# A change to a kernel

A Trainium2 kernel in raw Bass. Each change is traced through the code before it is run; then its result is given, and at the end why.

## The inputs

From the reference program:

~~~python
kernel_name = 'mk_early_fusion_d1_tok_img1024_r4_aae693'
~~~

The reference program's inputs, by name, type and shape:

~~~text
x: float32 [64, 3, 96, 96]
txt: float32 [64, 77, 256]
L0_tok_W: float32 [256, 768]
L0_tok_b: float32 [256]
L0_tok_cls_token: float32 [1, 1, 256]
L0_tok_pos_enc: float32 [1, 37, 256]
L0_attn_W_in: float32 [256, 1024]
L0_attn_conv_w: float32 [512, 4]
L0_attn_conv_b: float32 [512]
L0_attn_W_x: float32 [512, 48]
L0_attn_W_dt: float32 [16, 512]
L0_attn_b_dt: float32 [512]
L0_attn_A_log: float32 [512, 16]
L0_attn_D: float32 [512]
L0_attn_W_out: float32 [512, 256]
L0_ffn_index_b: int32 [512]
L0_ffn_index_t: int32 [512]
L0_ffn_sw1: float32 [128, 256]
L0_ffn_sb1: float32 [128]
L0_ffn_sw2: float32 [128, 256]
L0_ffn_sb2: float32 [128]
L0_ffn_sw3: float32 [256, 128]
L0_ffn_sb3: float32 [256]
L0_ffn_s_ln_g: float32 [128]
L0_ffn_s_ln_b: float32 [128]
L0_ffn_sg_w: float32 [1, 256]
L0_ffn_sg_b: float32 [1]
L0_ffn_eg_w: float32 [8, 256]
L0_ffn_eg_b: float32 [8]
L0_ffn_exp_bias: float32 [8]
L0_ffn_ew1: float32 [8, 128, 256]
L0_ffn_eb1: float32 [8, 128]
L0_ffn_ew2: float32 [8, 128, 256]
L0_ffn_eb2: float32 [8, 128]
L0_ffn_ew3: float32 [8, 256, 128]
L0_ffn_eb3: float32 [8, 256]
L0_ffn_sel_ln_g: float32 [128]
L0_ffn_sel_ln_b: float32 [128]
~~~

## The kernel

This version passes the check below. Parts that the changes do not touch are left out, as marked.

~~~python
from contextlib import ExitStack
import concourse.bass as bass
from concourse import mybir
ALU = mybir.AluOpType
ACT = mybir.ActivationFunctionType
AX = mybir.AxisListType
F32 = mybir.dt.float32
I32 = mybir.dt.int32
P = 128
EPS = 1e-5
BIG = 1e30
A_TOP = -1e-26
ON_POOL = (1, 4, 6, 9, 11, 13)
def fusion_kernel(nc, x_patches, txt_t, tok_w, tok_b, cls_t, pos_t, w_in, conv_w, conv_b, w_x, w_dt, b_dt,
                  a_log, d_skip, w_out, index_b, index_t, sw1, sb1, sw2, sb2, sw3, sb3, s_ln_g, s_ln_b,
                  gate_w, sg_b, eg_b, exp_bias, ew1, eb1, ew2, eb2, ew3, eb3, sel_ln_g, sel_ln_b, out):
    GROUPS, _, FK, IMG2 = x_patches.shape
    SEQ = 2
    IMG = IMG2 // SEQ
    TXT = txt_t.shape[-1]
    T = 1 + IMG + TXT
    TOK = SEQ * T
    DM = out.shape[2]
    DC = DM // P
    DI = d_skip.shape[0] * d_skip.shape[1]
    CH = DI // P
    NQ = 4
    DQ = P // NQ
    J = P // DQ
    NI = a_log.shape[3]
    NS = NQ * NI
    UNITS = CH * NI
    UNIT = J * TOK
    TAPS = conv_w.shape[2]
    PAD = TAPS - 1
    R = w_dt.shape[0]
    H = sw3.shape[0]
    BATCH = GROUPS * SEQ
    ROWS = BATCH * T
    XRING, SLOTS, HRING = 8, 2, 4
# ... lines 41 to 43 left out
    E = gate_w.shape[2] - 1
    ON_DVE = tuple(k for k in range(UNITS) if k not in ON_POOL)
    N_DVE, N_POOL = len(ON_DVE), len(ON_POOL)
    bc_scratch = nc.dram_tensor("bc_scratch", (2, 2 * NS, TOK), F32, kind="Internal").ap()
    u_scratch = nc.dram_tensor("u_scratch", (2, J, DQ, 2 * TOK), F32, kind="Internal").ap()
# ... lines 49 to 53 left out
    with ExitStack() as whole:
        def sem(name):
            return whole.enter_context(nc.semaphore(name))
        def sb_in(stack, name, shape, dt=F32):
            return stack.enter_context(nc.sbuf_tensor(name, shape, dt))
        psum = whole.enter_context(nc.psum_tensor("psum", [P, 8, 512], F32))
        raw = sb_in(whole, "raw", [P, 2, MT], I32)
        pos_f = sb_in(whole, "pos_f", [P, 2, MT])
        tmp_f = sb_in(whole, "tmp_f", [P, 2, MT])
        ok_f = sb_in(whole, "ok_f", [P, 2, MT])
        row_f = sb_in(whole, "row_f", [P, MT])
        to_f = sb_in(whole, "to_f", [P, MT])
        row_i = sb_in(whole, "row_i", [P, MT], I32)
        to_i = sb_in(whole, "to_i", [P, MT], I32)
        idx_in = sem("idx_in")
        idx_step = sem("idx_step")
        IDX_STEPS = 15
        with ExitStack() as ctx:
            def sb(name, shape, dt=F32):
                return sb_in(ctx, name, shape, dt)
            tokw = sb("tokw", [P, FK, DM])
            tokb = sb("tokb", [P, DC])
            cls = sb("cls", [P, DC])
            pos = sb("pos", [P, DC, 1 + IMG])
            win = sb("win", [P, DC, 2 * DI])
            cw = sb("cw", [P, CH, TAPS])
            cb = sb("cb", [P, CH])
            conv_d = sb("conv_d", [P, CH, TAPS + 1, P])
            ones = sb("ones", [P, TOK])
            wx = sb("wx", [P, CH, 2 * NS + R])
            wdt = sb("wdt", [64, DI])
            a_neg = sb("a_neg", [P, CH, J, NI])
            dsk = sb("dsk", [P, CH])
            skip_w = sb("skip_w", [P, CH, P])
            wout = sb("wout", [P, CH, DM])
            w12 = sb("w12", [P, DC, 2 * H])
            b12 = sb("b12", [P, 2 * H])
            w3 = sb("w3", [P, DM])
            b3 = sb("b3", [P, DM])
            lng = sb("lng", [P, 1])
            lnb = sb("lnb", [P, 1])
            ident = sb("ident", [P, P])
            fold = sb("fold", [P, DQ])
            mean_w = sb("mean_w", [P, P])
            cent_d = sb("cent_d", [P, P])
            neg_mean = sb("neg_mean", [P, P])
            xp = sb("xp", [P, FK, IMG2])
            h0 = sb("h0", [P, HRING, DC, TOK])
# ... lines 102 to 111 left out
            dbl = sb("dbl", [64, TOK])
# ... lines 113 to 120 left out
            h2 = sb("h2", [P, 2, SEQ, DM])
# ... lines 122 to 136 left out
            cent_h = xr[:, 0, 2, 0:P]
            lnb_row = xr[:, 0, 3, 0:P]
            gw3 = xr[:, 1].rearrange("p j t -> p (j t)")[:, 0:DM]
# ... lines 140 to 146 left out
            f3_ps = psum[0:T, AB, 0:SEQ * DM].rearrange("p (s d) -> p s d", s=SEQ)
            h2_ps = psum[0:T, AB, 0:SEQ * DM].rearrange("p (s d) -> p s d", s=SEQ)
            f12_ps = psum[0:T, AB, 0:SEQ * 2 * H].rearrange("p (s d) -> p s d", s=SEQ)
            vt_ps = psum[:, AB, 0:TOK].rearrange("p (s t) -> p s t", s=SEQ)
            dbl_ps = psum[0:2 * NS + R, BB, 0:TOK]
            x2t_ps = psum[:, BB, 0:DC * TOK].rearrange("p (c s t) -> p c s t", c=DC, s=SEQ)
            tok_ps = psum[:, CB, 0:DC * IMG2].rearrange("p (c t) -> p c t", c=DC)
            var_ps = psum[:, CB, 0:TOK]
            rstd_ps = psum[:, CB, TOK:2 * TOK]
            def x_bank(half):
# ... lines 157 to 162 stand in the diff
            const_act = sem("const_act")
            const_pe = sem("const_pe")
            const_ev = sem("const_ev")
            bias_in = sem("bias_in")
            xp_in = sem("xp_in")
            txt_in = sem("txt_in")
            tok_mm = sem("tok_mm")
            img_done = sem("img_done")
# ... lines 171 to 198 left out
            delta_out_s = (sem("delta_out_lo"), sem("delta_out_hi"))
# ... lines 200 to 222 left out
            mv3_done = sem("mv3_done")
            lv3_done = sem("lv3_done")
            rs3_done = sem("rs3_done")
            vs_done = sem("vs_done")
            vt_mm = sem("vt_mm")
            vt_ev = sem("vt_ev")
# ... lines 229 to 259 stand in the diff
                else:
                    e.wait_ge(c_dve, N_DVE * i + ON_DVE.index(k) + 1)
            with nc.Block() as block:
                @block.sync
                def _(sp):
                    def load_patches(g):
                        sp.dma_start(xp[:], x_patches[g]).then_inc(xp_in, 16)
                    def load_text(g, r):
                        for s in range(SEQ):
                            sp.dma_start(h0[:, r, :, s * T + 1 + IMG:(s + 1) * T], txt_t[g, :, :, s]).then_inc(txt_in, 16)
                    def keep_u(half):
                        rows = u_scratch[half].rearrange("j d x -> (j d) x")
                        sp.dma_start(rows, u[:, 2 * half:2 * half + 2].rearrange("p c t -> p (c t)")).then_inc(u_out_s[half], 16)
                    def delta_rows(half):
                        return delta_scratch[half].rearrange("j d (z t) -> (j d) z t", t=T)
                    def keep_delta(half):
                        sp.dma_start(delta_rows(half)[:, :, 1:],
                                     delta[:, 2 * half:2 * half + 2].rearrange("p c (s t) -> p (c s) t", s=SEQ)[:, :, 1:]
                                     ).then_inc(delta_out_s[half], 16)
                    def spread(scratch, dst, half, done):
                        rows = scratch[half].rearrange("j d x -> d j x")
                        for q in range(NQ):
                            sp.dma_start(dst[q * DQ:(q + 1) * DQ, half].rearrange("p j c t -> p j (c t)"),
                                         rows).then_inc(done[half], 16)
                    def spread_half(g, half):
                        need(sp, dbu_done, UNITS * (g - 1) + UNITS // 2 * (half + 1))
                        need(sp, exp_done, UNITS * (g - 1) + UNITS // 2 * (half + 1))
                        sp.wait_ge(u_out_s[half], 16 * (g + 1))
                        spread(u_scratch, u4, half, u_in)
                        sp.wait_ge(delta_out_s[half], 16 * (g + 2))
                        spread(delta_scratch, delta4, half, delta_in)
                    def rows_out(buf, p, lo, done):
                        for q in range(NQ):
                            rows = bc_scratch[p, lo + q * NI:lo + (q + 1) * NI].rearrange("n t -> (n t)")
                            sp.dma_start(buf[q * DQ:(q + 1) * DQ, p].rearrange("p n t -> p (n t)"),
                                         rows.partition_broadcast(DQ)).then_inc(done, 16)
                    def body(i, r):
                        p = (r + 1) % 2
                        if runs(i + 3):
                            sp.wait_ge(tok_mm, i + 3)
                            load_patches(i + 3)
                        if runs(i + 1):
                            sp.wait_ge(dbl_ev, i + 2)
                            sp.dma_start(bc_scratch[p], dbl[0:2 * NS, :]).then_inc(bc_out, 16)
                            sp.wait_ge(bc_out, 16 * (i + 2))
                            rows_out(bbc, p, 0, b_in)
                            rows_out(cbc, p, NS, c_in)
                            for half in range(2):
                                sp.wait_ge(delta_done, 2 * i + 3 + half)
                                keep_delta(half)
                            for half in range(2):
                                sp.wait_ge(u_done, 2 * i + 3 + half)
                                keep_u(half)
                            spread_half(i + 1, 0)
                        if runs(i + 3):
                            need(sp, h2_mm, i)
                            sp.wait_ge(cent_mm, i + 3)
                            load_text(i + 3, (r + 3) % HRING)
                        if runs(i - 3):
                            sp.wait_ge(o_done, i - 2)
                            sp.dma_start(out_groups[i - 3], ob[0:T]).then_inc(out_out, 16)
                        if runs(i - 1):
                            sp.wait_ge(h2_ev, i)
# ... lines 323 to 334 stand in the diff
                                     delta[:, 2 * half:2 * half + 2].rearrange("p c t -> p (c t)")).then_inc(delta_out_s[half], 16)
                    over_steps(sp, body)
                    sp.wait_ge(h2_out, 16 * GROUPS)
                    sp.wait_ge(out_out, 16 * GROUPS)
                @block.tensor
                def _(pe):
                    def project(p, bank, at):
                        for c in range(2):
                            for k in range(DC):
                                mm = pe.matmul(bank[:, c], win[:, k, at + c * P:at + (c + 1) * P], xh[:, p, k],
                                               start=(k == 0), stop=(k == DC - 1))
                        return mm
                    def tokens(g):
                        pe.wait_ge(xp_in, 16 * (g + 1))
                        need(pe, xs_done, 2 * g)
                        for c in range(DC):
                            for k in range(FK):
                                mm = pe.matmul(tok_ps[:, c], tokw[:, k, c * P:(c + 1) * P], xp[:, k],
                                               start=(k == 0), stop=(k == FK - 1))
                        mm.then_inc(tok_mm, 1)
                    def center(g, r):
                        pe.wait_ge(img_done, g + 1)
                        pe.wait_ge(txt_in, 16 * SEQ * (g + 1))
                        for c in range(DC):
                            for k in range(DC):
                                mm = pe.matmul(pair(CB)[:, c], (cent_d if c == k else neg_mean)[:], h0[:, r, k],
                                               start=(k == 0), stop=(k == DC - 1))
                        mm.then_inc(cent_mm, 1)
                    def var(g):
                        pe.wait_ge(sq_done, g + 1)
                        for k in range(DC):
                            mm = pe.matmul(var_ps, mean_w[:], sq[:, k], start=(k == 0), stop=(k == DC - 1))
                        mm.then_inc(var_mm, 1)
                    def proj_x(g, p, half):
                        if half == 0:
                            pe.wait_ge(xh_done, g + 1)
                        elif runs(g - 4):
                            pe.wait_ge(x2t_ev, g - 3)
                        else:
                            need(pe, delta_done, 2 * g)
                        project(p, x_bank(half), 2 * half * P).then_inc(xi_mm, 1)
                    def convolve(g, half):
                        pe.wait_ge(xi_ev, 2 * g + 1 + half)
                        if half == 1:
                            pe.wait_ge(xs_done, 2 * g + 1)
                        for c in range(2):
                            at = 2 * half + c
                            for t in range(TAPS):
                                pe.matmul(pair(CB)[:, c].rearrange("p (s t) -> p s t", s=SEQ), conv_d[:, at, t],
                                          xi[:, at, :, t:t + T], start=(t == 0), stop=False)
                            mm = pe.matmul(pair(CB)[:, c], conv_d[:, at, TAPS], ones[:], start=False, stop=True)
                        mm.then_inc(conv_mm, 1)
                    def proj_z(g, p, half):
                        if half == 1:
                            pe.wait_ge(sz_done, 2 * g + 1)
                        elif runs(g + 1):
                            pe.wait_ge(xi_ev, 2 * g + 4)
                        else:
# ... lines 393 to 398 stand in the diff
                        else:
                            pe.wait_ge(xi_ev, 2)
                        for c in range(CH):
                            mm = pe.matmul(dbl_ps, wx[:, c], xs[:, p, c], start=(c == 0), stop=(c == CH - 1))
                        mm.then_inc(dbl_mm, 1)
                    def proj_delta(g):
# ... lines 405 to 428 left out
                    def out_proj(g, r):
                        pe.wait_ge(y_done, CH // 2 * (g + 1))
# ... lines 431 to 442 left out
                    def h2_turn(g):
# ... lines 444 to 446 left out
                        elif runs(g + 2):
                            pe.wait_ge(sz_done, 2 * GROUPS)
# ... lines 449 to 454 left out
                    def ffn_in(g):
# ... lines 456 to 460 left out
                        for s in range(SEQ):
                            for k in range(DC):
                                pe.matmul(f12_ps[:, s], x2t[:, k, s], w12[:, k], start=(k == 0), stop=False)
                            mm = pe.matmul(f12_ps[:, s], ones[0:1, 0:T], b12[0:1], start=False, stop=True)
                        mm.then_inc(f12_mm, 1)
                    def v_turn(g):
                        pe.wait_ge(vs_done, g + 1)
                        if runs(g + 4):
                            pe.wait_ge(delta_done, 2 * g + 9)
                        for s in range(SEQ):
# ... lines 471 to 476 stand in the diff
                            mm = pe.matmul(f3_ps[:, s], vt[:, s], w3[:], start=False, stop=True)
                        mm.then_inc(f3_mm, 1)
                    def body(i, r):
                        p = r % 2
                        for k in range(UNITS):
                            if runs(i):
                                reduce_states(i, r, k)
                            if k == 0 and runs(i + 2):
                                tokens(i + 2)
                            if k == 1 and runs(i + 1):
                                proj_bcdt(i + 1, 1 - p)
                            if k == 1 and runs(i + 2):
                                center(i + 2, (r + 2) % HRING)
                            if k == 7 and runs(i - 3):
                                v_turn(i - 3)
                            if k == 8 and runs(i - 3):
                                ffn_out(i - 3, 1 - p)
                            if k == 3 and runs(i + 1):
                                proj_delta(i + 1)
                            if k == 7 and runs(i + 2):
                                var(i + 2)
                            if k == 9 and runs(i - 1):
                                out_proj(i - 1, (r - 1) % HRING)
                            if k == 6 and runs(i - 2):
                                h2_turn(i - 2)
                            if k == 9 and runs(i + 2):
                                proj_x(i + 2, p, 0)
                            if k == 9 and runs(i + 2):
                                proj_x(i + 2, p, 1)
                            if k == 11 and runs(i - 2):
                                ffn_in(i - 2)
                            if k == 11 and runs(i + 2):
                                convolve(i + 2, 0)
                            if k == 13 and runs(i + 1):
                                proj_z(i + 1, 1 - p, 0)
                            if k == 14 and runs(i + 2):
# ... lines 513 to 530 stand in the diff
                        c, n, v = k // NI, k % NI, UNITS * i + k
                        if k == 0:
                            act.wait_ge(delta_in[0], 16 * NQ * (i + 1))
                        if k == UNITS // 2:
                            act.wait_ge(delta_in[1], 16 * NQ * (i + 1))
                        back = (k - SLOTS) % UNITS
# ... lines 537 to 545 left out
                    def center_out(g, p):
                        act.wait_ge(cent_mm, g + 1)
                        nc.scalar.activation(xh[:, p], pair(CB), ACT.Copy).then_inc(cent_done, 1)
                    def square(g):
                        nc.scalar.activation(sq[:], pair(CB), ACT.Square).then_inc(sq_done, 1)
                    def rstd_out(g):
                        act.wait_ge(var_mm, g + 1)
                        nc.scalar.activation(lnv[:], var_ps, ACT.Ln, bias=eps[:, 0:1]).then_inc(lnv_done, 1)
                        act.wait_ge(lnv_done, g + 1)
                        nc.scalar.activation(rstd_ps, lnv[:], ACT.Exp, scale=-0.5).then_inc(rstd_done, 1)
                    def x_out(g, half):
                        act.wait_ge(xi_mm, 2 * g + 1 + half)
                        need(act, conv_mm, 2 * g - 1 + half)
                        nc.scalar.activation(xi[:, 2 * half:2 * half + 2, :, PAD:],
                                             x_bank(half).rearrange("p c (s t) -> p c s t", s=SEQ), ACT.Copy).then_inc(xi_ev, 1)
                    def x_gate(g, half):
                        act.wait_ge(conv_mm, 2 * g + 1 + half)
                        need(act, delta_done, 2 * g)
                        nc.scalar.activation(x_tanh[:, 2 * half:2 * half + 2], pair(CB), ACT.Tanh).then_inc(xt_done, 1)
# ... lines 565 to 567 left out
                    def dbl_copy(g):
                        act.wait_ge(dbl_mm, g + 1)
                        need(act, bc_out, 16 * g)
                        nc.scalar.activation(dbl[0:2 * NS + R, :], dbl_ps, ACT.Copy).then_inc(dbl_ev, 1)
# ... lines 572 to 575 left out
                    def softplus_exp(g):
                        act.wait_ge(abs_done, 2 * g + 2)
                        nc.scalar.activation(soft[:], soft[:], ACT.Exp, scale=-1.0).then_inc(spe_done, 1)
# ... lines 579 to 620 left out
                    def body(i, r):
                        p = r % 2
                        for k in range(UNITS):
# ... lines 624 to 656 left out
                            if k == 12 and runs(i + 2):
                                x_out(i + 2, 0)
                            if k == 13 and runs(i + 2):
                                x_out(i + 2, 1)
                            if k == 13 and runs(i - 2):
                                ffn_tanh(i - 2)
                            if k == 14 and runs(i + 2):
                                x_gate(i + 2, 0)
                            if k == 13 and runs(i - 1):
                                ln2_rstd(i - 1)
                            if k == 14 and runs(i - 1):
# ... lines 668 to 682 stand in the diff
                        v = UNITS * i + k
                        dve.wait_ge(exp_done, v + 1)
                        dve.wait_ge(dbu_done, v + 1)
                        x = xr[:, k % XRING].rearrange("p j t -> p (j t)")
                        nc.vector.tensor_tensor_scan(x if k in ON_POOL else slot(k), slot(k), x, 0.0,
                                                     ALU.mult, ALU.add).then_inc(scan_done, 1)
                    def times_c(i, p, k):
                        if k in ON_POOL:
                            return
                        if k == ON_DVE[0]:
                            dve.wait_ge(c_in, 16 * NQ * (i + 1))
                        dve.wait_ge(scan_done, UNITS * i + k + 1)
                        nc.vector.tensor_tensor(xr[:, k % XRING], slot(k).rearrange("p (j t) -> p j t", j=J),
                                                cbc[:, p, k % NI].unsqueeze(1).to_broadcast([P, J, TOK]),
                                                ALU.mult).then_inc(c_dve, 1)
                    def y_out(g, p, half):
                        dve.wait_ge(red_mm, UNITS * g + 2 * NI * (half + 1))
                        need(dve, h2_mm, g - 1)
                        nc.vector.tensor_tensor(y[:, p, 2 * half:2 * half + 2], pair(YB), sz[:, p, 2 * half:2 * half + 2],
                                                ALU.mult).then_inc(y_done, 1)
                    def image_tokens(g, r):
                        dve.wait_ge(tok_mm, g + 1)
                        nc.vector.tensor_tensor(
                            h0[:, r].rearrange("p c (s t) -> p c s t", s=SEQ)[:, :, :, 1:1 + IMG],
                            tok_ps.rearrange("p c (s t) -> p c s t", s=SEQ),
                            pos[:, :, 1:].unsqueeze(2).to_broadcast([P, DC, SEQ, IMG]), ALU.add).then_inc(img_done, 1)
                    def normalize(g, p):
                        dve.wait_ge(rstd_done, g + 1)
                        dve.wait_ge(cent_done, g + 1)
                        nc.vector.tensor_tensor(xh[:, p], xh[:, p], rstd_ps.unsqueeze(1).to_broadcast([P, DC, TOK]),
                                                ALU.mult).then_inc(xh_done, 1)
                    def x_silu(g, p, half):
                        dve.wait_ge(xt_done, 2 * g + 1 + half)
                        need(dve, red_mm, UNITS * (g - 2) + (2 * half + 1) * NI + 1)
                        nc.vector.scalar_tensor_tensor(out=xs[:, p, 2 * half:2 * half + 2], in0=x_tanh[:, 2 * half:2 * half + 2],
                                                       scalar=1.0, in1=pair(CB), op0=ALU.add, op1=ALU.mult).then_inc(xs_done, 1)
                    def z_silu(g, p, half):
                        dve.wait_ge(zt_done, 2 * g + 1 + half)
                        nc.vector.scalar_tensor_tensor(out=sz[:, p, 2 * half:2 * half + 2], in0=z_tanh[:], scalar=1.0,
                                                       in1=pair(BB), op0=ALU.add, op1=ALU.mult).then_inc(sz_done, 1)
                    def delta_out(g):
                        dve.wait_ge(spl_done, g + 1)
                        for half in range(2):
                            need(dve, u_done, 2 * g)
                            need(dve, delta_in[half], 16 * NQ * g)
                            nc.vector.scalar_tensor_tensor(out=delta[:, 2 * half:2 * half + 2], in0=dt_bank(half), scalar=0.0,
                                                           in1=soft[:, 2 * half:2 * half + 2], op0=ALU.max,
                                                           op1=ALU.add).then_inc(delta_done, 1)
# ... lines 731 to 762 left out
                    def body(i, r):
# ... lines 764 to 798 left out
                            if k == 13 and runs(i - 2):
                                ffn_gate(i - 2)
                            if k == 13 and runs(i - 2):
                                ln3_stats(i - 2)
                    count = [0]
                    def index(ins):
# ... lines 805 to 868 stand in the diff
                        c, n, v = k // NI, k % NI, UNITS * i + k
                        if k == 0:
                            pool.wait_ge(b_in, 16 * NQ * (i + 1))
                            pool.wait_ge(u_in[0], 16 * NQ * (i + 1))
                        if k == UNITS // 2:
                            pool.wait_ge(u_in[1], 16 * NQ * (i + 1))
                        need(pool, red_mm, v - XRING + 1)
                        nc.gpsimd.tensor_tensor(xr[:, k % XRING], u4[:, c // 2, :, c % 2],
                                                bbc[:, p, n].unsqueeze(1).to_broadcast([P, J, TOK]),
                                                ALU.mult).then_inc(dbu_done, 1)
                    def times_c(i, p, k):
                        if k == ON_POOL[0]:
                            pool.wait_ge(c_in, 16 * NQ * (i + 1))
                        pool.wait_ge(scan_done, UNITS * i + k + 1)
                        nc.gpsimd.tensor_tensor(xr[:, k % XRING], xr[:, k % XRING],
                                                cbc[:, p, k % NI].unsqueeze(1).to_broadcast([P, J, TOK]),
                                                ALU.mult).then_inc(c_pool, 1)
                    def u_out(g, p, half):
# ... lines 887 to 889 left out
                        nc.gpsimd.tensor_tensor(u[:, lo:hi], delta[:, lo:hi], xs[:, p, lo:hi], ALU.mult).then_inc(u_done, 1)
                    def body(i, r):
                        p = r % 2
                        q = 1 - p
                        for k in range(UNITS):
                            if runs(i) and k in ON_POOL:
                                times_c(i, p, k)
                            if k + LEAD < UNITS:
                                if runs(i):
                                    dbu(i, p, k + LEAD)
                            elif runs(i + 1):
                                dbu(i + 1, q, k + LEAD - UNITS)
                            if k == 7 and runs(i + 1):
                                u_out(i + 1, q, 0)
                                u_out(i + 1, q, 1)
                    nc.gpsimd.memset(ident[:], 0.0).then_inc(const_pool, 1)
                    nc.gpsimd.memset(mean_w[:], 1.0 / DM).then_inc(const_pool, 1)
                    nc.gpsimd.memset(delta[:], BIG).then_inc(const_pool, 1)
                    nc.gpsimd.memset(plus[:], 1.0).then_inc(const_pool, 1)
                    nc.gpsimd.memset(xi[:], 0.0).then_inc(const_pool, 1)
                    nc.gpsimd.memset(eps[:], EPS).then_inc(const_pool, 1)
                    pool.wait_ge(const_pool, 6)
                    nc.gpsimd.affine_select(out=ident[:], in_=ident[:], compare_op=ALU.not_equal, fill=1.0, base=0,
# ... lines 913 to 921 stand in the diff
                return sb_in(ctx, name, shape, dt)
            e1 = sb("e1", [P, DC, E * H])
            e2 = sb("e2", [P, DC, E * H])
            e3 = sb("e3", [P, E, DM])
            eb1b = sb("eb1b", [P, E * H])
            eb2b = sb("eb2b", [P, E * H])
            eb3r = sb("eb3r", [E, DM])
# ... lines 929 to 1001 left out
            with nc.Block() as block:
# ... lines 1003 to 1096 left out
                def _(dve):
# ... lines 1098 to 1141 left out
                    def bias_in(m):
# ... lines 1143 to 1232 left out
def kernel(**inputs):
# ... lines 1234 to 1240 left out
    B, C, HW, _ = a["x"].shape
    PATCH, SEQ = 16, 2
    S = HW // PATCH
    G = B // SEQ
    DM = a["tok_W"].shape[0]
    R = a["attn_W_dt"].shape[0]
    E, H, _ = a["ffn_ew1"].shape
# ... lines 1248 to 1251 left out
    w_x = a["attn_W_x"]
    NS = a["attn_A_log"].shape[1]
# ... lines 1254 to 1273 left out
    T = 1 + S * S + a["txt"].shape[1]
# ... lines 1275 to 1278 left out
~~~

## The check

Each version is built for the chip and then run in the instruction-level simulator with its race detector on. The run must end, and the outputs must be finite and agree with the reference within bounds. A version can fail by a data race, a semaphore race, a deadlock, NaN or inf, wrong values, a read of memory that it has not written, or a refusal by the build. The simulator fills memory that was never written with NaN and refuses most reads of bytes that still belong to an earlier tile.

## Change 1, to the kernel above

~~~diff
--- before.py
+++ after.py
@@ -157,6 +157,8 @@
                 return pair((CB, BB)[half])
             def dt_bank(half):
                 return pair((AB, BB)[half])
+            token_in = sem("token_in")
+            conv_in = sem("conv_in")
             const_in = sem("const_in")
             const_pool = sem("const_pool")
             const_dve = sem("const_dve")
@@ -229,31 +231,43 @@
             f3_mm = sem("f3_mm")
             o_done = sem("o_done")
             out_out = sem("out_out")
+            token_loads = [(tokw[:], tok_w), (tokb[:], tok_b), (cls[:], cls_t), (pos[:], pos_t)]
+            conv_loads = [(win[:], w_in), (cw[:], conv_w), (cb[:], conv_b)]
             const_loads = [
-                (tokw[:], tok_w), (tokb[:], tok_b), (cls[:], cls_t), (pos[:], pos_t), (win[:], w_in),
-                (cw[:], conv_w), (cb[:], conv_b), (wx[:], w_x), (wdt[32:32 + R, :], w_dt),
+                (wx[:], w_x), (wdt[32:32 + R, :], w_dt),
                 (wdt[32 + R:33 + R, :], b_dt), (a_neg[:], a_log), (dsk[:], d_skip), (wout[:], w_out),
                 (w12[:, :, 0:H], sw1), (w12[:, :, H:2 * H], sw2), (w3[:], sw3),
                 (b12[:, 0:H], sb1.partition_broadcast(P)), (b12[:, H:2 * H], sb2.partition_broadcast(P)),
                 (b3[:], sb3.partition_broadcast(P)), (lng[:], s_ln_g), (lnb[:], s_ln_b),
             ]
+            TOKEN_IN = 16 * len(token_loads)
+            CONV_IN = 16 * len(conv_loads)
             CONST_IN = 16 * len(const_loads)
             CONST_POOL = 8
-            CONST_DVE = 14 + 2 * DC + CH * (2 + TAPS)
+            DVE_TOKENS = 4 + 2 * DC
+            DVE_CONV = DVE_TOKENS + 2 + CH * (1 + TAPS)
+            CONST_DVE = DVE_CONV + 8 + CH
             def need(e, semaphore, value):
                 if not isinstance(value, int) or value > 0:
                     e.wait_ge(semaphore, value)
             def runs(g):
                 return not isinstance(g, int) or 0 <= g < GROUPS
-            def over_steps(e, body):
+            def over_steps(e, body, first=None, ready=None, last=None):
                 turns = (GROUPS - 8) // HRING
                 for i in range(-2, 3):
-                    body(i, i % HRING)
+                    if i == -2 and first is not None:
+                        first()
+                    else:
+                        body(i, i % HRING)
+                    if i == -1 and ready is not None:
+                        ready()
                 with e.Fori(0, turns) as turn:
                     for j in range(HRING):
                         body(HRING * turn + 3 + j, (3 + j) % HRING)
                 for i in range(3 + HRING * turns, GROUPS + 3):
                     body(i, i % HRING)
+                    if i == GROUPS - 1 and last is not None:
+                        last()
             def product_done(e, i, k):
                 if k in ON_POOL:
                     e.wait_ge(c_pool, N_POOL * i + ON_POOL.index(k) + 1)
@@ -323,12 +337,16 @@
                             sp.dma_start(h2_groups[i - 1], h2[0:T, p]).then_inc(h2_out, 16)
                         if runs(i + 1):
                             spread_half(i + 1, 1)
+                    load_patches(0)
+                    for dst, src in token_loads:
+                        sp.dma_start(dst, src).then_inc(token_in, 16)
+                    load_text(0, 0)
+                    for dst, src in conv_loads:
+                        sp.dma_start(dst, src).then_inc(conv_in, 16)
+                    for dst, src in const_loads:
+                        sp.dma_start(dst, src).then_inc(const_in, 16)
                     sp.dma_start(raw[:, 0], index_b).then_inc(idx_in, 16)
                     sp.dma_start(raw[:, 1], index_t).then_inc(idx_in, 16)
-                    for dst, src in const_loads:
-                        sp.dma_start(dst, src).then_inc(const_in, 16)
-                    load_patches(0)
-                    load_text(0, 0)
                     sp.wait_ge(const_pool, CONST_POOL)
                     for half in range(2):
                         sp.dma_start(delta_scratch[half].rearrange("j d x -> (j d) x"),
@@ -393,6 +411,8 @@
                             pe.wait_ge(delta_done, 2 * g + 2)
                         project(p, pair(BB), (CH + 2 * half) * P).then_inc(z_mm, 1)
                     def proj_bcdt(g, p):
+                        if isinstance(g, int) and g == 0:
+                            pe.wait_ge(const_in, CONST_IN)
                         pe.wait_ge(xs_done, 2 * g + 2)
                         if not isinstance(g, int) or g > 0:
                             pe.wait_ge(sz_done, 2 * g)
@@ -471,6 +491,8 @@
                             mm = pe.transpose(vt_ps[:, s], vv[0:T, s], ident[0:T, 0:T])
                         mm.then_inc(vt_mm, 1)
                     def ffn_out(g, p):
+                        if not isinstance(g, int) or g == 0:
+                            pe.wait_ge(bias_in, 16 * 2 * SEQ)
                         pe.wait_ge(vt_ev, g + 1)
                         for s in range(SEQ):
                             pe.matmul(f3_ps[:, s], plus[0:T + 1], h2[0:T + 1, p, s], start=True, stop=False)
@@ -513,18 +535,28 @@
                                 convolve(i + 2, 1)
                             if k == 15 and runs(i + 1):
                                 proj_z(i + 1, 1 - p, 1)
-                    pe.wait_ge(const_in, CONST_IN)
-                    pe.wait_ge(const_pool, CONST_POOL)
-                    pe.wait_ge(const_dve, CONST_DVE)
-                    for o in range(DC):
-                        for k in range(DC):
-                            pe.matmul(psum[:, 0, o * 2 * H:(o + 1) * 2 * H], (cent_d if o == k else neg_mean)[:], w12[:, k],
-                                      start=(k == 0), stop=(k == DC - 1))
-                    pe.matmul(psum[:, 1, 0:DM], cent_h, gw3, start=True, stop=True)
-                    pe.matmul(psum[:, 1, DM:2 * DM], lnb_row, w3[:], start=True, stop=True).then_inc(const_pe, 1)
-                    pe.wait_ge(const_ev, 3)
-                    pe.wait_ge(bias_in, 16 * 2 * SEQ)
-                    over_steps(pe, body)
+                    def first():
+                        pe.wait_ge(token_in, TOKEN_IN)
+                        tokens(0)
+                        pe.wait_ge(const_dve, DVE_TOKENS)
+                        center(0, 0)
+                        var(0)
+                        pe.wait_ge(conv_in, CONV_IN)
+                        proj_x(0, 0, 0)
+                        proj_x(0, 0, 1)
+                        pe.wait_ge(const_dve, DVE_CONV)
+                        convolve(0, 0)
+                        convolve(0, 1)
+                    def ready():
+                        pe.wait_ge(const_in, CONST_IN)
+                        pe.wait_ge(const_dve, CONST_DVE)
+                        for o in range(DC):
+                            for k in range(DC):
+                                pe.matmul(psum[:, 0, o * 2 * H:(o + 1) * 2 * H], (cent_d if o == k else neg_mean)[:], w12[:, k],
+                                          start=(k == 0), stop=(k == DC - 1))
+                        pe.matmul(psum[:, 1, 0:DM], cent_h, gw3, start=True, stop=True)
+                        pe.matmul(psum[:, 1, DM:2 * DM], lnb_row, w3[:], start=True, stop=True).then_inc(const_pe, 1)
+                    over_steps(pe, body, first, ready)
                 @block.scalar
                 def _(act):
                     def exps(i, p, k):
@@ -668,15 +700,23 @@
                                 h2_scale(i - 1, 1 - p)
                             if k == 15 and runs(i + 1):
                                 z_gate(i + 1, 0)
-                    act.wait_ge(const_in, CONST_IN)
-                    nc.scalar.activation(a_neg[:], a_neg[:], ACT.Exp).then_inc(const_act, 1)
-                    act.wait_ge(const_pool, CONST_POOL)
-                    act.wait_ge(const_dve, CONST_DVE)
-                    act.wait_ge(const_ev, 3)
-                    for half in range(2):
-                        for s in range(SEQ):
-                            act.dma_start(h2[T:T + 1, half, s], b3[0:1]).then_inc(bias_in, 16)
-                    over_steps(act, body)
+                    def first():
+                        act.wait_ge(const_pool, CONST_POOL)
+                        center_out(0, 0)
+                        square(0)
+                        rstd_out(0)
+                        x_out(0, 0)
+                        x_out(0, 1)
+                        act.wait_ge(const_in, CONST_IN)
+                        nc.scalar.activation(a_neg[:], a_neg[:], ACT.Exp).then_inc(const_act, 1)
+                        x_gate(0, 0)
+                    def ready():
+                        act.wait_ge(const_dve, CONST_DVE)
+                        act.wait_ge(const_ev, 3)
+                        for half in range(2):
+                            for s in range(SEQ):
+                                act.dma_start(h2[T:T + 1, half, s], b3[0:1]).then_inc(bias_in, 16)
+                    over_steps(act, body, first, ready)
                 @block.vector
                 def _(dve):
                     def scan(i, k):
@@ -805,64 +845,81 @@
                         count[0] += 1
                         ins.then_inc(idx_step, 1)
                         dve.wait_ge(idx_step, count[0])
-                    dve.wait_ge(idx_in, 32)
-                    index(nc.vector.tensor_copy(pos_f[:], raw[:]))
-                    for j, size in ((0, BATCH), (1, T)):
-                        index(nc.vector.tensor_scalar(tmp_f[:, j], pos_f[:, j], 0.0, float(size), ALU.is_lt, ALU.mult))
-                        index(nc.vector.tensor_tensor(pos_f[:, j], pos_f[:, j], tmp_f[:, j], ALU.add))
-                        index(nc.vector.tensor_scalar(tmp_f[:, j], pos_f[:, j], 0.0, float(size - 1), ALU.max, ALU.min))
-                        index(nc.vector.tensor_tensor(ok_f[:, j], tmp_f[:, j], pos_f[:, j], ALU.is_equal))
-                    index(nc.vector.scalar_tensor_tensor(out=row_f[:], in0=tmp_f[:, 0], scalar=float(T), in1=tmp_f[:, 1],
-                                                         op0=ALU.mult, op1=ALU.add))
-                    index(nc.vector.tensor_tensor(ok_f[:, 0], ok_f[:, 0], ok_f[:, 1], ALU.mult))
-                    index(nc.vector.tensor_scalar(ok_f[:, 0], ok_f[:, 0], -float(2 * ROWS), float(2 * ROWS), ALU.mult, ALU.add))
-                    index(nc.vector.tensor_tensor(to_f[:], row_f[:], ok_f[:, 0], ALU.add))
-                    index(nc.vector.tensor_copy(row_i[:], row_f[:]))
-                    index(nc.vector.tensor_copy(to_i[:], to_f[:]))
-                    assert count[0] == IDX_STEPS
+                    def rows():
+                        dve.wait_ge(idx_in, 32)
+                        index(nc.vector.tensor_copy(pos_f[:], raw[:]))
+                        for j, size in ((0, BATCH), (1, T)):
+                            index(nc.vector.tensor_scalar(tmp_f[:, j], pos_f[:, j], 0.0, float(size), ALU.is_lt, ALU.mult))
+                            index(nc.vector.tensor_tensor(pos_f[:, j], pos_f[:, j], tmp_f[:, j], ALU.add))
+                            index(nc.vector.tensor_scalar(tmp_f[:, j], pos_f[:, j], 0.0, float(size - 1), ALU.max, ALU.min))
+                            index(nc.vector.tensor_tensor(ok_f[:, j], tmp_f[:, j], pos_f[:, j], ALU.is_equal))
+                        index(nc.vector.scalar_tensor_tensor(out=row_f[:], in0=tmp_f[:, 0], scalar=float(T), in1=tmp_f[:, 1],
+                                                             op0=ALU.mult, op1=ALU.add))
+                        index(nc.vector.tensor_tensor(ok_f[:, 0], ok_f[:, 0], ok_f[:, 1], ALU.mult))
+                        index(nc.vector.tensor_scalar(ok_f[:, 0], ok_f[:, 0], -float(2 * ROWS), float(2 * ROWS), ALU.mult, ALU.add))
+                        index(nc.vector.tensor_tensor(to_f[:], row_f[:], ok_f[:, 0], ALU.add))
+                        index(nc.vector.tensor_copy(row_i[:], row_f[:]))
+                        index(nc.vector.tensor_copy(to_i[:], to_f[:]))
+                        assert count[0] == IDX_STEPS
                     done = [0]
                     def const(ins):
                         done[0] += 1
                         ins.then_inc(const_dve, 1)
-                    const(nc.vector.memset(dbl[32:64, :], 1.0))
-                    const(nc.vector.memset(ones[:], 1.0))
-                    dve.wait_ge(const_in, CONST_IN)
-                    const(nc.vector.tensor_scalar(win[:, :, DI:], win[:, :, DI:], 0.5, None, ALU.mult))
-                    const(nc.vector.tensor_scalar(cw[:], cw[:], 0.5, None, ALU.mult))
-                    const(nc.vector.tensor_scalar(cb[:], cb[:], 0.5, None, ALU.mult))
-                    for k in range(DC):
-                        const(nc.vector.tensor_scalar(pos[:, k, 1:], pos[:, k, 1:], tokb[:, k:k + 1], None, ALU.add))
-                    for k in range(DC):
-                        const(nc.vector.tensor_tensor(
-                            h0[:, :, k].rearrange("p a (s t) -> p a s t", s=SEQ)[:, :, :, 0],
-                            cls[:, k:k + 1].unsqueeze(2).to_broadcast([P, HRING, SEQ]),
-                            pos[:, k, 0:1].unsqueeze(2).to_broadcast([P, HRING, SEQ]), ALU.add))
-                    dve.wait_ge(const_act, 1)
-                    const(nc.vector.tensor_scalar(a_neg[:], a_neg[:], -1.0, A_TOP, ALU.mult, ALU.min))
-                    const(nc.vector.tensor_scalar(gw3, w3[:], lng[:, 0:1], None, ALU.mult))
-                    const(nc.vector.tensor_copy(lnb_row, lnb[:, 0:1].to_broadcast([P, P])))
-                    dve.wait_ge(const_pool, CONST_POOL)
-                    const(nc.vector.tensor_tensor(cent_d[:], ident[:], mean_w[:], ALU.subtract))
-                    const(nc.vector.tensor_scalar(neg_mean[:], mean_w[:], -1.0, None, ALU.mult))
-                    const(nc.vector.tensor_scalar(cent_h, ident[:], -1.0 / H, None, ALU.add))
-                    const(nc.vector.tensor_tensor(fold[:], ident[:, 0:DQ], ident[:, DQ:2 * DQ], ALU.add))
-                    for q in range(2, NQ):
-                        dve.wait_ge(const_dve, done[0])
-                        const(nc.vector.tensor_tensor(fold[:], fold[:], ident[:, q * DQ:(q + 1) * DQ], ALU.add))
-                    for c in range(CH):
-                        const(nc.vector.tensor_scalar(skip_w[:, c], ident[:], dsk[:, c:c + 1], None, ALU.mult))
+                    def conv_weights(c):
                         for t in range(TAPS):
                             const(nc.vector.tensor_scalar(conv_d[:, c, t], ident[:], cw[:, c, t:t + 1], None, ALU.mult))
                         const(nc.vector.tensor_scalar(conv_d[:, c, TAPS], ident[:], cb[:, c:c + 1], None, ALU.mult))
-                    assert done[0] == CONST_DVE
-                    dve.wait_ge(const_pe, 1)
-                    nc.vector.tensor_copy(w12[:], psum[:, 0, 0:2 * DM].rearrange("p (k h) -> p k h", k=DC)).then_inc(const_ev, 1)
-                    nc.vector.tensor_copy(w3[:], psum[:, 1, 0:DM]).then_inc(const_ev, 1)
-                    nc.vector.tensor_tensor(b3[:], psum[:, 1, DM:2 * DM], b3[:], ALU.add).then_inc(const_ev, 1)
-                    dve.wait_ge(const_ev, 3)
-                    for half in range(2):
-                        dve.wait_ge(delta_out_s[half], 16)
-                    over_steps(dve, body)
+                    def first():
+                        const(nc.vector.memset(dbl[32:64, :], 1.0))
+                        const(nc.vector.memset(ones[:], 1.0))
+                        dve.wait_ge(const_pool, CONST_POOL)
+                        const(nc.vector.tensor_tensor(cent_d[:], ident[:], mean_w[:], ALU.subtract))
+                        const(nc.vector.tensor_scalar(neg_mean[:], mean_w[:], -1.0, None, ALU.mult))
+                        dve.wait_ge(token_in, TOKEN_IN)
+                        for k in range(DC):
+                            const(nc.vector.tensor_scalar(pos[:, k, 1:], pos[:, k, 1:], tokb[:, k:k + 1], None, ALU.add))
+                        for k in range(DC):
+                            const(nc.vector.tensor_tensor(
+                                h0[:, :, k].rearrange("p a (s t) -> p a s t", s=SEQ)[:, :, :, 0],
+                                cls[:, k:k + 1].unsqueeze(2).to_broadcast([P, HRING, SEQ]),
+                                pos[:, k, 0:1].unsqueeze(2).to_broadcast([P, HRING, SEQ]), ALU.add))
+                        assert done[0] == DVE_TOKENS
+                        dve.wait_ge(const_dve, DVE_TOKENS)
+                        image_tokens(0, 0)
+                        dve.wait_ge(conv_in, CONV_IN)
+                        const(nc.vector.tensor_scalar(cw[:], cw[:], 0.5, None, ALU.mult))
+                        const(nc.vector.tensor_scalar(cb[:], cb[:], 0.5, None, ALU.mult))
+                        dve.wait_ge(const_dve, done[0])
+                        conv_weights(0)
+                        conv_weights(1)
+                        normalize(0, 0)
+                        conv_weights(2)
+                        conv_weights(3)
+                        assert done[0] == DVE_CONV
+                        dve.wait_ge(const_in, CONST_IN)
+                        const(nc.vector.tensor_scalar(win[:, :, DI:], win[:, :, DI:], 0.5, None, ALU.mult))
+                        const(nc.vector.tensor_tensor(fold[:], ident[:, 0:DQ], ident[:, DQ:2 * DQ], ALU.add))
+                        for q in range(2, NQ):
+                            dve.wait_ge(const_dve, done[0])
+                            const(nc.vector.tensor_tensor(fold[:], fold[:], ident[:, q * DQ:(q + 1) * DQ], ALU.add))
+                        const(nc.vector.tensor_scalar(gw3, w3[:], lng[:, 0:1], None, ALU.mult))
+                        const(nc.vector.tensor_copy(lnb_row, lnb[:, 0:1].to_broadcast([P, P])))
+                        const(nc.vector.tensor_scalar(cent_h, ident[:], -1.0 / H, None, ALU.add))
+                        for c in range(CH):
+                            const(nc.vector.tensor_scalar(skip_w[:, c], ident[:], dsk[:, c:c + 1], None, ALU.mult))
+                        x_silu(0, 0, 0)
+                        dve.wait_ge(const_act, 1)
+                        const(nc.vector.tensor_scalar(a_neg[:], a_neg[:], -1.0, A_TOP, ALU.mult, ALU.min))
+                        assert done[0] == CONST_DVE
+                        for half in range(2):
+                            dve.wait_ge(delta_out_s[half], 16)
+                    def ready():
+                        rows()
+                        dve.wait_ge(const_pe, 1)
+                        nc.vector.tensor_copy(w12[:], psum[:, 0, 0:2 * DM].rearrange("p (k h) -> p k h", k=DC)).then_inc(const_ev, 1)
+                        nc.vector.tensor_copy(w3[:], psum[:, 1, 0:DM]).then_inc(const_ev, 1)
+                        nc.vector.tensor_tensor(b3[:], psum[:, 1, DM:2 * DM], b3[:], ALU.add).then_inc(const_ev, 1)
+                    over_steps(dve, body, first, ready)
                 @block.gpsimd
                 def _(pool):
                     def dbu(i, p, k):
@@ -913,9 +970,7 @@
                                             pattern=[[-1, P]], channel_multiplier=1).then_inc(const_pool, 1)
                     pool.wait_ge(const_pool, 7)
                     nc.gpsimd.tensor_copy(plus[0:T], ident[0:T, 0:T]).then_inc(const_pool, 1)
-                    pool.wait_ge(const_in, CONST_IN)
-                    pool.wait_ge(const_dve, CONST_DVE)
-                    pool.wait_ge(const_ev, 3)
+                    pool.wait_ge(const_pe, 1)
                     over_steps(pool, body)
         with ExitStack() as ctx:
             def sb(name, shape, dt=F32):
~~~

### Trace

1. Hunks in order.
- Hunk 1 adds the semaphores `token_in` and `conv_in`.
- Hunk 2 splits `const_loads` into three lists, recounts `CONST_DVE`, and gives `over_steps` the hooks `first` (replacing `body(-2)`), `ready` (after `body(-1)`) and `last`.
- Hunk 3 reorders the SP loads.
- Hunks 4 and 5 add waits in `proj_bcdt` (`const_in`) and `ffn_out` (`bias_in`).
- Hunk 6 gives PE `first` and `ready`. `ready` touches PSUM banks 0 and 1, `w12`, `w3`, `cent_h`, `gw3` and `lnb_row`.
- Hunk 7 does the same for ACT (`a_neg`, the bias DMAs into `h2`).
- Hunk 8 does it for DVE (all derived constants, `rows`, the `w12`/`w3`/`b3` copies).
- Hunk 9 leaves Pool with only `wait_ge(const_pe, 1)`.

2. Counts on `const_dve`. Up to the first assert: `dbl`, `ones`, `cent_d`, `neg_mean` make 4, and the `pos` and `h0` loops add 2*DC, which equals `DVE_TOKENS`. Then `cw` and `cb` make 2, and four `conv_weights` calls of TAPS+1 fit `CH * (1 + TAPS)` with CH = 4 (`u` is handled as two halves of two chunks). The rest: `win` 1, `fold` 1 plus q = 2, 3, then `gw3`, `lnb_row`, `cent_h`, `skip_w` CH, `a_neg` 1, giving 8 + CH. All three asserts hold, and the total is the old 14 + 2*DC + CH*(2+TAPS).

3. DMA semaphores. Each list waits for 16 times its own length, the full sum, so a partial count cannot pass as completion. `txt_in` 32 and `xp_in` 16 are met before the next loads, which wait for `cent_mm` and `tok_mm`.

4. Is `first` equal to `body(-2)`? For i = -2 only `runs(i + 2)` holds among the printed cases of PE, ACT and DVE. PE: tokens, center, var, proj_x twice, convolve twice. All are present for g = 0. ACT's printed tail ends with `x_gate(i + 2, 0)` at k = 14 and `z_gate(i + 1, 0)` at k = 15, so `x_gate(.., 1)` belongs to the next step. Part of ACT's and DVE's bodies is left out; what is printed agrees with `first`.

5. Does the prologue run to its end? PE `tokens(0)` gives `tok_mm` 1, and DVE `image_tokens` gives `img_done` 1. PE `center` gives `cent_mm` 1; ACT copies and squares; PE `var` follows, and ACT gives `rstd_done`. DVE has only conv weights for chunks 0 and 1 before `normalize`, so `xh_done` reaches 1. PE `proj_x(0, 0, 1)` has `need(delta_done, 0)`, no wait. DVE reaches `DVE_CONV` without PE. `convolve(0, 0)` gives `conv_mm` 1; ACT does the `a_neg` exponential, raises `const_act`, then runs `x_gate`; DVE `x_silu` gives `xs_done` 1, which frees `convolve(0, 1)`. DVE waits for `const_act` only after that, and it is already raised. No cycle here.

6. Is `win` read while DVE scales it? `proj_x` reads columns 0 to 4*P = DI; DVE writes `win[:, :, DI:]`. The columns are disjoint. `proj_z(0)` reads the scaled half in `body(-1)`, before `ready` waits for `CONST_DVE`. Yet `proj_bcdt(0)` at k = 1 has `pe.wait_ge(xs_done, 2)`; the second increment is a DVE instruction in `body(-1)`, issued after the scaling. The Trainium skill's TensorE page calls the DVE queue strict FIFO, and the op between also drains. Ordered.

7. Who orders `mean_w`, `ident`, `xi`'s zeros and `plus` for PE, whose `const_pool` wait is gone? DVE waits `const_pool` 8 before `cent_d`, and PE waits `const_dve` at `DVE_TOKENS` before `center`. Transitive. ACT waits `const_pool` itself, for `eps` and `xi`.

8. `wx` and `wdt` in `body(-1)`: the new `pe.wait_ge(const_in, CONST_IN)` covers them. `fold` and `skip_w` serve steps with `runs(i)`, i at least 0, behind `ready`. `a_neg` read by `exps(0, ..)`: `delta_in` 64 follows `keep_delta`, which follows `delta_done` from DVE after `first`. Closed the same way even if the read comes early.

9. `xr` holds `cent_h`, `lnb_row` and `gw3`. Pool's `dbu(0, ..)` overwrites slots 0 and 1. Pool waits `const_pe` 1, raised by the last matmul of `ready`, and the skill says matmuls complete in program order. Safe.

10. Does that Pool wait close a cycle? Pool's `u_out(0)` now comes after PE's `body(-1)`. SP stalls at `u_done` in its `body(-1)`. PE's `body(-1)` needs, among others, `xp_in` 32 and `txt_in` 64, both loaded in SP's `body(-2)`; `delta_done` 2 from DVE, whose needs there are `spl_done` 1, `u_done` 0 and `delta_in` 0; and `xi_ev` 4, `xs_done` 3, `sz_done` 1 from ACT and DVE. Nothing printed there needs Pool. An ACT `exps(0, 0)` issued ahead inside `body(-1)` would wait for `delta_in[0]`, hence for Pool, and could block `x_gate` or `z_gate`. Where `exps` is called is left out; this stays open.

11. Banks 0 and 1 in `ready`. At that moment BB holds `proj_z(0, 1)` and CB holds `convolve(1, 1)`, both unread. The bank numbers are left out. Were AB meant, `proj_x(1, 1)` has waited `delta_done` 2, so its readers are done; YB is unused before i = 0. PE then enters `body(0)` without `const_ev`. The wait at the head of `reduce_states` is left out; unit 0 is on DVE, whose `times_c(0, .., 0)` comes after its `ready` copies, so the product it consumes orders them.

12. Removed `const_ev` waits. ACT waits `const_ev` 3, then issues the bias DMAs; `ffn_out` waits `bias_in` 64, ordering `w3` and `h2` row T. For i = 3 in the loop g is a register expression, and `not isinstance(g, int)` keeps that wait. `ffn_in(0)` comes at i = 2; its input, the evacuated `x2t`, comes from an engine past its `ready`, so `w12` is ordered. `b3` is read after `const_ev` 3.

13. `rows` runs on DVE with its own step waits; `row_i` and `to_i` live in the outer stack and serve the second block. SP raises `idx_in` with no dependence on DVE.

14. Weighing. No printed line gives a race or a missing write. The riskiest new access is PE's `ready` reading `cent_h` and `gw3` out of `xr` after step -1; `pool.wait_ge(const_pe, 1)` closes it. What remains is a hang if ACT leads with `exps`, or an overwritten bank, both in unseen lines. A pass is the forecast.

Verdict before the run: it passes the check (chance of passing: 75 in 100).

### Result

The version passed the check.

## Why change 1 passed

A near version failed with a data race:

~~~text
RaceCondition: Single-core race (core 0)
READ(pos) without proper synchronization with prior op WRITE(pos) which is DVE instruction #5, but this READ is only synchronized with DVE instructions through #0.
Prior Instruction I-5516 : DVE TensorScalarPtr wait:S[token_in]>=64 out=[dt.float32@pos_set+1:[[74, 128], [1, 36]]] in=[dt.float32@pos_set+1:[[74, 128], [1, 36]], dt.float32@tokb_set:[[2, 128], [1, 1]]] op0=AluOpType.add reverse0=False op1=AluOpType.bypass reverse1=False apply_transpose=False is_tensor_scalar_addr=False is_scalar_tensor_tensor=False is_tensor_tensor_scan=False negate_second_output=False  update:S[const_dve]++1
[cut]
~~~

From that version to this one:

~~~diff
--- before.py
+++ after.py
@@ -885,4 +885,5 @@
                                 pos[:, k, 0:1].unsqueeze(2).to_broadcast([P, HRING, SEQ]), ALU.add))
                         assert done[0] == DVE_TOKENS
+                        dve.wait_ge(const_dve, DVE_TOKENS)
                         image_tokens(0, 0)
                         dve.wait_ge(conv_in, CONV_IN)
~~~

The riskiest place is DVE's new `first()`. It writes `pos[:, k, 1:]` through `const(...)`, and soon afterwards `image_tokens(0, 0)` reads `pos[:, :, 1:]` on the same engine. The wait on `tok_mm` inside `image_tokens` orders only PE's tokens. Nothing in PE's `tokens(0)` depends on `const_dve`.

The deciding rule is on the Trainium skill's VectorE page: the drain after a DVE op does not make a same-engine read-after-write safe. The race detector enforces the same for `pos`. Here `dve.wait_ge(const_dve, DVE_TOKENS)` supplies the completion wait: 4 + 2*DC, which is 8 with the two columns of `tokb_set` in the message, covers every `pos` and `h0` constant.

The near version lacks only that line. Its message names the write as DVE #5, the `pos_set+1` add with wait `token_in` >= 64. Two memsets, `cent_d` and `neg_mean` come before it, so it is the k = 0 add. The read is synchronized only through #0. The read's id is cut. The `h0` loop reads only column 0 of `pos`, and does so before the restored wait, so the read which that wait repairs is `image_tokens(0, 0)`, directly after it.

In the kernel before the change, the read came in `body`, after DVE's `wait_ge(const_pe, 1)`, which PE raised only after waiting for all of `CONST_DVE`. Whether the chip would read stale `pos` without the line is not run.

The trace in hindsight. The forecast was right, but the trace never tested the `pos` read: step 5 passes over `image_tokens` and step 14 names `xr` as the riskiest access.

Step 5, "DVE reaches `DVE_CONV` without PE", is false: `conv_weights(2)` and `(3)` follow `normalize(0, 0)`, which needs `rstd_done`, hence PE's `var_mm`. PE issues `var` earlier, so no cycle arises. Step 5's "only conv weights" is false too: the `conv_in` wait, the `cw` and `cb` scalings and a `const_dve` wait also precede `normalize`.

Step 6 relied on FIFO order; the fold loop's `dve.wait_ge(const_dve, done[0])` covers `win`.

Steps 4, 10, 11 and 12 rested partly on left-out lines. The pass settles, for the simulator, the doubts about an early `exps` and the banks.

To carry over. When prologue work moves so that a Vector instruction reads what earlier Vector instructions wrote, look between them for a wait that covers the writers, on their own semaphore or on another engine's result raised after that engine waited for them, or for an explicit drain; neither queue order nor a wait on another engine's unrelated result stands in for it.
